# A change to a kernel

A Trainium2 kernel in raw Bass. Each change is traced through the code before it is run; then its result is given, and at the end why.

## The inputs

From the reference program:

~~~python
kernel_name = 'mk_flamingo_gated_d2_seqx_r2_9564f7'
~~~

The reference program's inputs, by name, type and shape:

~~~text
x: float32 [2, 1024, 512]
ctx_512: float32 [2, 2048, 256]
g_xattn: float32 [2]
g_ffn: float32 [2]
L0_xattn_Wk: float32 [512, 512]
L0_xattn_bk: float32 [512]
L0_xattn_Wq: float32 [512, 512]
L0_xattn_bq: float32 [512]
L0_xattn_Wv: float32 [512, 512]
L0_xattn_bv: float32 [512]
L0_xattn_Wck: float32 [256, 512]
L0_xattn_bck: float32 [512]
L0_xattn_Wcq: float32 [512, 512]
L0_xattn_bcq: float32 [512]
L0_xattn_Wcv: float32 [256, 512]
L0_xattn_bcv: float32 [512]
L0_xattn_Wp: float32 [512, 512]
L0_xattn_bp: float32 [512]
L0_ffn_Ws: float32 [512, 8]
L0_ffn_bs: float32 [8]
L0_ffn_W1: float32 [8, 512, 2048]
L0_ffn_b1: float32 [8, 2048]
L0_ffn_W2: float32 [8, 2048, 512]
L0_ffn_b2: float32 [8, 512]
L1_xattn_Wq: float32 [512, 512]
L1_xattn_bq: float32 [512]
L1_xattn_Wk: float32 [256, 512]
L1_xattn_bk: float32 [512]
L1_xattn_Wv: float32 [256, 512]
L1_xattn_bv: float32 [512]
L1_xattn_Wo: float32 [512, 512]
L1_xattn_bo: float32 [512]
L1_ffn_Wr: float32 [512, 8]
L1_ffn_W1: float32 [8, 512, 2048]
L1_ffn_b1: float32 [8, 2048]
L1_ffn_W2: float32 [8, 2048, 512]
L1_ffn_b2: float32 [8, 512]
~~~

## The kernel

This version passes the check below. Parts that the changes do not touch are left out, as marked.

~~~python
from contextlib import ExitStack
import concourse.bass as bass
import numpy as np
from concourse import mybir
F32 = mybir.dt.float32
F32R = mybir.dt.float32r
BF16 = mybir.dt.bfloat16
FP16 = mybir.dt.float16
I32 = mybir.dt.int32
ALU = mybir.AluOpType
ACT = mybir.ActivationFunctionType
AX = mybir.AxisListType
P = 128
B, T, D = 2, 1024, 512
TC, CC = 2048, 256
HEADS, HD = 16, 32
GH = P // HD
NG = HEADS // GH
UNITS = B * NG
BLK = 512
N = B * T
NTILE = N // P
E, F = 8, 2048
FT = F // P
SCALE = float(np.float32(1.0 / np.sqrt(HD)))
EPS = 1e-5
LOW = -1e30
DMA = 16
class Phase:
    def __init__(self, nc, name):
        self.nc, self.name, self.stack, self.sems = nc, name, ExitStack(), []
    def __enter__(self):
        self.stack.__enter__()
        return self
    def __exit__(self, *what):
        if self.sems and what[0] is None and self.name != "keep":
            numbers = sorted(s.num for s in self.sems)
            runs = [n for n in numbers if n - 1 not in numbers]
            for first, after in zip(runs, runs[1:] + [numbers[-1] + 1]):
                self.nc.all_engine_barrier(
                    sems_to_clear=range(first, max(n for n in numbers if n < after) + 1))
        return self.stack.__exit__(*what)
    def sb(self, name, shape, dtype=F32):
        return self.stack.enter_context(self.nc.sbuf_tensor(f"{self.name}_{name}", shape, dtype))
    def ps(self, name, shape=(P, BLK), dtype=F32):
        return self.stack.enter_context(self.nc.psum_tensor(f"{self.name}_{name}", list(shape), dtype))
    def sem(self, name):
        self.sems.append(self.stack.enter_context(self.nc.semaphore(f"{self.name}_{name}")))
        return self.sems[-1]
def constants(nc, keep, g_xattn, g_ffn):
# ... lines 51 to 56 left out
    with Phase(nc, "const") as ph:
# ... lines 58 to 60 left out
        filled, made, loaded, done, ends = (ph.sem(x) for x in ("filled", "made", "loaded", "done", "ends"))
        with nc.Block() as block:
            @block.sync
            def _(sp):
                sp.dma_start(c["gates"][:, 0:2], g_xattn.partition_broadcast(P)).then_inc(loaded, DMA)
                sp.dma_start(c["gates"][:, 2:4], g_ffn.partition_broadcast(P)).then_inc(loaded, DMA)
# ... lines 67 to 82 left out
            def _(dve):
                dve.wait_ge(made, 1)
                dve.tensor_copy(c["identr"][:, :], c["ident"][:, :])
                dve.tensor_copy(c["maskq"][:, :], tri[:, 0, :])
                dve.tensor_copy(c["maskk"][:, :], tri[:, 1, :])
                dve.tensor_copy(c["lowerb"][:, :], tri[:, 2, :])
                dve.tensor_copy(c["onesb"][:, :], c["onesf"][:, :])
                dve.tensor_copy(c["slot"][:, :], sloti[:, :]).then_inc(done, 1)
                dve.wait_ge(done, 1)
            @block.scalar
            def _(act):
                act.wait_ge(loaded, 2 * DMA)
                act.activation(c["tanhg"][:, :], c["gates"][:, :], ACT.Tanh).then_inc(ends, 1)
                act.wait_ge(ends, 1)
    return c
def project(nc, name, c, src, tokens, width, norm, rows_out, cols_out):
    C, NT, J = width // P, BLK // P, tokens // BLK
    units = 4 * (len(rows_out) + len(cols_out))
    n_rows = 4 * len(rows_out)
    RING = 4
    PAIRS = B * J // 2
    NORM_AT = 2 if units > 4 else 0
    TURN_AT = max(units // 2, 3)
    with Phase(nc, name) as ph:
# ... lines 107 to 131 left out
        before = [sum(stores[q] for q in range(k % RING, k, RING)) for k in range(units)]
        whole = [sum(stores[q] for q in range(s, units, RING)) for s in range(RING)]
        def loop(eng, body):
            with eng.Fori(0, PAIRS - 1) as i:
                for par in range(2):
                    body(i * 2 + par, par, False)
            for par in range(2):
                body(2 * PAIRS - 2 + par, par, par == 1)
        with nc.Block() as block:
# ... lines 141 to 175 left out
            def _(pool):
                pool.dma_start(xin[:, :, :], src[0:BLK, :].rearrange("(t p) d -> p t d", p=P)).then_inc(x_in, DMA)
                with pool.Fori(1, B * J) as i:
                    pool.wait_ge(x_used, i)
                    pool.sem_inc(x_asked, 1)
                    pool.dma_start(xin[:, :, :], src[bass.ds(i * BLK, BLK), :].rearrange("(t p) d -> p t d", p=P)
                                   ).then_inc(x_in, DMA)
            @block.tensor
            def _(pe):
                def turn_tokens(i):
                    pe.wait_ge(normed, i + 1)
                    for ch in range(C):
                        pe.wait_ge(xT_ready, i * C + (ch + 1))
                        for t in range(NT):
                            mm = pe.transpose(turn[ch % 2][:, t * P:(t + 1) * P], xn[:, t, ch * P:(ch + 1) * P],
                                              c["ident"][:, :])
                        mm.then_inc(turned, 1)
                def body(i, par, last):
                    pe.wait_ge(xT_ready, i * C + (C + 2))
                    for k in range(units):
                        if k == TURN_AT and not last:
                            turn_tokens(i + 1)
                        if k % 4 == 0:
# ... lines 199 to 218 left out
            def _(act):
                def deviation(i):
                    if norm:
                        act.wait_ge(var_ready, i + 1)
                        act.activation(std[:, :], mv[:, :, 1], ACT.Sqrt, bias=c["eps"][:, :]).then_inc(std_ready, 1)
                def turned_high(i, par, first=False):
                    for ch in range(C):
                        act.wait_ge(turned, i * C + (ch + 1))
                        if not first and ch == 0:
                            act.wait_ge(product, (i - 1) * units + 1)
                        act.activation(xH[par][:, ch, :], turn[ch % 2][:, :], ACT.Copy).then_inc(x_high, 1)
                def body(i, par, last):
                    for k in range(units):
                        if k == NORM_AT and not last:
                            deviation(i + 1)
                        if k == TURN_AT and not last:
                            turned_high(i + 1, 1 - par)
                        if k >= n_rows:
                            continue
                        act.wait_ge(product, i * units + (k + 2))
                        act.wait_ge(stored[k % RING], i * (DMA * whole[k % RING]) + (DMA * before[k] + 1))
                        act.activation(high[:, k % RING, :], bank[k % RING][:, :], ACT.Identity,
                                       bias=br[:, k // 4, k % 4:k % 4 + 1]).then_inc(split_high, 1)
# ... lines 242 to 250 left out
            def _(dve):
# ... lines 252 to 254 left out
                def prepare(i, first=False):
                    dve.wait_ge(x_in, i * DMA + DMA)
                    if norm:
# ... lines 258 to 265 left out
                        dve.wait_ge(std_ready, i + 1)
                        dve.reciprocal(rstd[:, :], std[:, :]).then_inc(chain, 1)
                        dve.wait_ge(chain, i * links + 2)
                        if not first:
                            dve.wait_ge(turned, i * C)
                        for t in range(NT):
                            op = dve.tensor_scalar(xn[:, t, :], xin[:, t, :], mv[:, t, 0:1], rstd[:, t:t + 1],
                                                   ALU.subtract, ALU.mult)
                        op.then_inc(normed, 1)
                        dve.wait_ge(normed, i + 1)
                        dve.sem_inc(x_used, 1)
                    else:
                        dve.sem_inc(normed, 1)
                def turned_low(i, par):
                    for ch in range(C):
                        dve.wait_ge(x_high, i * C + (ch + 1))
                        dve.tensor_tensor(xL[par][:, ch, :], turn[ch % 2][:, :], xH[par][:, ch, :].bitcast(F32),
                                          ALU.subtract).then_inc(xT_ready, 1)
                    if not norm:
                        dve.sem_inc(x_used, 1)
                def body(i, par, last):
                    rows = 0
                    for k in range(units):
                        if k == NORM_AT and not last:
                            prepare(i + 1)
                        if k == TURN_AT and not last:
                            turned_low(i + 1, 1 - par)
                        s = k % RING
                        if k < n_rows:
                            rows += 1
                            dve.wait_ge(split_high, i * n_rows + rows)
                            dve.scalar_tensor_tensor(out=lowp[:, s, :], in0=bank[s][:, :],
                                                     scalar=br[:, k // 4, k % 4:k % 4 + 1],
# ... lines 299 to 314 left out
QB = 256
STEP = 2
LEAD = 4
BUFS, TOPS, ROWS_DEEP = 2, 4, 10
class Unit:
    def __init__(self, keys, causal, q_src, k_src, v_src, y_dst, row):
        self.keys, self.causal, self.row = keys, causal, row
        self.q_src, self.k_src, self.v_src, self.y_dst = q_src, k_src, v_src, y_dst
class Job:
    def __init__(self, unit, u, qb, first):
# ... lines 325 to 332 left out
        self.groups = []
        for t in range(QB // P):
            n = (qb * (QB // P) + t + 1) * P if unit.causal else unit.keys
            self.parts = -(-n // BLK)
            for part in range(self.parts):
                cols = min(BLK, n - part * BLK)
                self.groups.append((t, part, cols, unit.causal and part == self.parts - 1))
        whole = [kb for kb, n0, masked in self.blocks if not masked]
        inner = [kb for kb in whole if kb < len(self.blocks) - 3]
        self.pooled = [kb for kb in inner if kb < 2 or kb % 2 == 0] if len(inner) > 2 else []
    def adds(self, step=None):
        below = [kb for kb in self.pooled if step is None or kb < step * STEP]
        return max(0, len(below) - 1)
class Plan:
    def __init__(self, units):
        self.units, self.jobs, n = units, [], 0
        for u, unit in enumerate(units):
            for qb in range(T // QB):
                self.jobs.append(Job(unit, u, qb, n))
                n += self.jobs[-1].steps
# ... lines 353 to 362 left out
        done = 0
        while done < len(due) and due[done] <= 0:
            self.place(done, -1)
            done += 1
        for m in range(n):
# ... lines 368 to 373 left out
            cols = 0
            while done < len(due) and self.free(done, m):
                j, g = self.groups[done]
                cols += self.jobs[j].groups[g][2]
                if need <= len(self.groups_at[m]) > 0 and cols > BLK:
                    break
                self.place(done, m)
# ... lines 381 to 394 left out
    def free(self, k, m):
        j = self.groups[k][0]
        job = self.jobs[j]
        if job.u >= BUFS and (len(self.unit_max_at) <= job.u - BUFS or m < self.unit_max_at[job.u - BUFS] + 5):
            return False
        if j >= ROWS_DEEP and m <= self.jobs[j - ROWS_DEEP].last:
            return False
        return j < TOPS or m > self.turns[j - TOPS]
    def place(self, k, m):
        self.groups_at[m].append(k)
        j = self.groups[k][0]
        if k + 1 < self.groups_before[j + 1]:
            return
        turn = -1 if m < 0 else m + 2
        if self.jobs[j].u >= BUFS:
            turn = max(turn, self.last_of[self.jobs[j].u - BUFS] + 2)
        assert turn < self.jobs[j].first
        self.turn_at[turn].append(j)
        self.turns.append(turn)
        self.max_at.append(m)
        if j + 1 == len(self.jobs) or self.jobs[j + 1].u > self.jobs[j].u:
            self.unit_max_at.append(m)
    def adds(self, m):
        done = sum(x.adds() for x in self.jobs if x.last < m)
        return done + sum(x.adds(m - x.first) for x in self.jobs if x.first < m <= x.last)
    def ends(self, m):
        j = self.job_of[m]
        return j if self.jobs[j].last == m else None
def attention(nc, name, c, units):
    plan = Plan(units)
    jobs, N_STEPS, N_JOBS = plan.jobs, plan.steps, len(plan.jobs)
    KEYS = max(u.keys for u in units)
    RING, SC, DEEP = 3, 3, 6
    ROWS = GH * QB // P
    with Phase(nc, name) as ph:
        KS = [ph.sb(f"keys{b}", [P, GH, KEYS], F32R) for b in range(BUFS)]
        QS = [ph.sb(f"queries{b}", [P, GH, T], F32R) for b in range(BUFS)]
        VS = [ph.sb(f"values{b}", [P, KEYS // P, P]) for b in range(BUFS)]
        KN = [ph.sb(f"keysn{b}", [P, KEYS], F32R) for b in range(BUFS)]
        QN = [ph.sb(f"queriesn{b}", [P, T], F32R) for b in range(BUFS)]
        probs = ph.sb("probs", [P, RING, STEP, GH, QB])
        psums = ph.sb("psums", [P, 2, GH, QB])
        parts = [ph.sb(f"parts{d}", [P, GH, QB // P, KEYS // BLK]) for d in range(ROWS_DEEP)]
        top = ph.sb("top", [P, TOPS, ROWS])
        topT = ph.sb("topT", [ROWS, TOPS, P], F32R)
        both = [ph.sb(f"both{d}", [P, 2, QB]) for d in range(DEEP)]
        den = [ph.sb(f"den{d}", [P, GH * QB // P]) for d in range(DEEP)]
        inv = [ph.sb(f"inv{d}", [P, GH * QB // P]) for d in range(DEEP)]
        over = [ph.sb(f"over{d}", [P, QB]) for d in range(DEEP)]
        y = [ph.sb(f"y{d}", [P, QB]) for d in range(DEEP)]
        rows = [nc.dram_tensor(f"{name}_rows{d}", (GH, QB), F32).ap() for d in range(DEEP)]
        sc = ph.ps("sc", (P, SC, BLK))
        mx = ph.ps("mx", (P, GH, BLK))
        acc = ph.ps("acc", (P, 2, QB))
        (scored, exped, valued, max_ready, max_read, top_ready, job_done, drained, inverted, normed, added,
         ones_set) = (ph.sem(x) for x in ("scored", "exped", "valued", "max_ready", "max_read", "top_ready",
                                          "job_done", "drained", "inverted", "normed", "added", "ones_set"))
        flat_in = [ph.sem(f"flat_in{b}") for b in range(BUFS)]
        stack_in = [ph.sem(f"stack_in{b}") for b in range(BUFS)]
        row_set = [ph.sem(f"row_set{d}") for d in range(ROWS_DEEP)]
        den_in, inv_out, over_in, y_out = ([ph.sem(f"{x}{d}") for d in range(DEEP)] for x in
                                           ("den_in", "inv_out", "over_in", "y_out"))
        FLAT, STACK, ROW = 2, 10, QB // P
        def load_flat(sp, u, piece):
            unit, b = units[u], u % BUFS
            if piece == 0:
                sp.dma_start(KN[b][:, 0:unit.keys].bitcast(F32), unit.k_src[unit.row, :, 0, :]).then_inc(flat_in[b], DMA)
            else:
                sp.dma_start(QN[b][:, :].bitcast(F32), unit.q_src[unit.row, :, 0, :]).then_inc(flat_in[b], DMA)
        def load_stack(sp, u, piece):
            unit, b = units[u], u % BUFS
            row, t = piece % 3, unit.keys // P // 4
            if piece < 3:
                half = (0, 1, 0)[row]
                sp.dma_start(KS[b][row * HD:(row + 1) * HD, :, 0:unit.keys].bitcast(F32),
                             unit.k_src[unit.row, :, half, :].rearrange("(h d) n -> d h n", d=HD)
                             ).then_inc(stack_in[b], DMA)
            elif piece < 6:
                half = (0, 0, 1)[row]
                sp.dma_start(QS[b][row * HD:(row + 1) * HD, :, :].bitcast(F32),
                             unit.q_src[unit.row, :, half, :].rearrange("(h d) n -> d h n", d=HD)
                             ).then_inc(stack_in[b], DMA)
            else:
                k0 = (piece - 6) * t
                sp.dma_start(VS[b][:, k0:k0 + t, :],
                             unit.v_src[unit.row, k0 * P:(k0 + t) * P, :].rearrange("(t p) f -> p t f", p=P)
                             ).then_inc(stack_in[b], DMA)
        with nc.Block() as block:
            @block.sync
            def _(sp):
                def set_row(j):
                    job = jobs[j]
                    sp.wait_ge(exped, plan.turn_item[j] + 1)
                    if job.u >= BUFS:
                        sp.wait_ge(valued, plan.last_of[job.u - BUFS] + 1)
                    q0 = job.qb * QB
                    for t in range(QB // P):
                        sp.dma_start(QS[job.u % BUFS][3 * HD:3 * HD + 1, :, q0 + t * P:q0 + (t + 1) * P].bitcast(F32),
                                     topT[t * GH:(t + 1) * GH, j % TOPS, :].bitcast(F32)
                                     ).then_inc(row_set[j % ROWS_DEEP], DMA)
                def take_den(j):
                    d = j % DEEP
                    sp.wait_ge(drained, j + 1)
                    sp.dma_start(den[d][:, :], both[d][0:P:HD, 1, :]).then_inc(den_in[d], DMA)
                def put_inv(j):
                    d = j % DEEP
                    sp.wait_ge(inverted, j + 1)
                    sp.dma_start(rows[d].rearrange("h (r q) -> (h r) q", r=HD), inv[d][:, :]).then_inc(inv_out[d], DMA)
                def take_over(j):
                    d = j % DEEP
                    sp.wait_ge(inv_out[d], DMA * (j // DEEP + 1))
                    sp.dma_start(over[d][:, :], rows[d].unsqueeze(1).to_broadcast([GH, HD, QB])
                                 ).then_inc(over_in[d], DMA)
                def store(j):
                    d, job = j % DEEP, jobs[j]
                    sp.wait_ge(normed, j + 1)
                    sp.dma_start(job.unit.y_dst[job.unit.row, :, job.qb * QB:(job.qb + 1) * QB], y[d][:, :]
                                 ).then_inc(y_out[d], DMA)
                for piece in range(FLAT):
                    load_flat(sp, 0, piece)
                for piece in range(STACK):
                    load_stack(sp, 0, piece)
                for piece in range(FLAT):
                    load_flat(sp, 1, piece)
                for j in plan.turn_at[-1]:
                    set_row(j)
                for piece in range(STACK):
                    load_stack(sp, 1, piece)
                for m in range(N_STEPS + 10):
                    for back, move in ((2, take_den), (5, put_inv), (6, take_over), (9, store)):
                        if 0 <= m - back < N_STEPS and plan.ends(m - back) is not None:
                            move(plan.ends(m - back))
                    for j in plan.turn_at.get(m, ()):
                        set_row(j)
                    for u in range(len(units) - BUFS):
                        piece = m - max(plan.unit_max_at[u], 0) - 1
                        if 0 <= piece < FLAT:
                            sp.wait_ge(max_ready, plan.unit_groups[u])
                            load_flat(sp, u + BUFS, piece)
                        for piece in range(2 * (m - plan.last_of[u] - 1), 2 * (m - plan.last_of[u])):
                            if 0 <= piece < STACK:
                                sp.wait_ge(valued, plan.last_of[u] + 1)
                                load_stack(sp, u + BUFS, piece)
                for d in range(DEEP):
                    sp.wait_ge(y_out[d], DMA * len(range(d, N_JOBS, DEEP)))
            @block.gpsimd
            def _(pool):
                for b in range(BUFS):
                    pool.memset(KS[b][3 * HD:3 * HD + 1, :, :].bitcast(F32), 1.0).then_inc(ones_set, 1)
                pool.wait_ge(ones_set, BUFS)
                def normalize(j):
                    d = j % DEEP
                    pool.wait_ge(over_in[d], DMA * (j // DEEP + 1))
                    if j >= DEEP:
                        pool.wait_ge(y_out[d], DMA * (j // DEEP))
                    pool.tensor_tensor(y[d][:, :], both[d][:, 0, :], over[d][:, :], ALU.mult).then_inc(normed, 1)
                for m in range(N_STEPS + 10):
                    if 0 <= m - 8 < N_STEPS and plan.ends(m - 8) is not None:
                        normalize(plan.ends(m - 8))
                    if m >= N_STEPS:
                        continue
                    j = plan.job_of[m]
                    job, s = jobs[j], m - jobs[j].first
                    here = [kb for kb in job.pooled if kb // STEP == s]
                    k = plan.adds(m)
                    ps = psums[:, j % 2, :, :]
                    for kb in here:
                        at = probs[:, m % RING, kb % STEP, :, :]
                        if kb == job.pooled[0]:
                            continue
                        pool.wait_ge(exped, plan.item[m, 2 * (kb % STEP) + 1] + 1)
                        if kb == job.pooled[1]:
                            if j >= 2:
                                pool.wait_ge(job_done, j - 1)
                            pool.tensor_tensor(ps, probs[:, m % RING, 0, :, :], at, ALU.add).then_inc(added, 1)
                        else:
                            pool.wait_ge(added, k)
                            pool.tensor_tensor(ps, ps, at, ALU.add).then_inc(added, 1)
                        k += 1
            @block.tensor
            def _(pe):
                def maxima(k):
                    j, g = plan.groups[k]
                    job, (t, part, cols, masked) = jobs[j], jobs[j].groups[g]
                    b = job.u % BUFS
                    if job.qb == 0 and g == 0:
                        pe.wait_ge(flat_in[b], FLAT * DMA * (job.u // BUFS + 1))
                    if k:
                        pe.wait_ge(max_read, k)
                    q0 = (job.qb * (QB // P) + t) * P
                    for h in range(GH):
                        rows_h = slice(h * HD, (h + 1) * HD)
                        mm = pe.matmul(mx[:, h, 0:cols], QN[b][rows_h, q0:q0 + P],
                                       KN[b][rows_h, part * BLK:part * BLK + cols], start=True, stop=True)
                    if masked:
                        for h in range(GH):
                            mm = pe.matmul(mx[:, h, cols - P:cols], c["identr"][:, :], c["maskq"][:, :],
                                           start=False, stop=True, skip_group_check=True)
                    mm.then_inc(max_ready, 1)
                def turn(j):
                    item = plan.turn_item[j]
                    pe.wait_ge(top_ready, j + 1)
                    if item >= SC:
                        pe.wait_ge(exped, item - SC + 1)
                    pe.transpose(sc[0:ROWS, item % SC, 0:P], top[:, j % TOPS, :], c["ident"][:, :]).then_inc(scored, 1)
                def scores(m, i):
                    j, item = plan.job_of[m], plan.item[m, i]
                    job = jobs[j]
                    b = job.u % BUFS
                    if m == job.first and i == 0:
                        if job.qb == 0:
                            pe.wait_ge(ones_set, min(job.u + 1, BUFS))
                            pe.wait_ge(stack_in[b], STACK * DMA * (job.u // BUFS + 1))
                        pe.wait_ge(row_set[j % ROWS_DEEP], ROW * DMA * (j // ROWS_DEEP + 1))
                    if item >= SC:
                        pe.wait_ge(exped, item - SC + 1)
                    kb, n0, masked = job.blocks[(m - job.first) * STEP + i // 2]
                    for half in range(2):
                        h = 2 * (i % 2) + half
                        out = sc[:, item % SC, half * QB:(half + 1) * QB]
                        mm = pe.matmul(out[:, n0:], KS[b][0:3 * HD + 1, h, kb * P:(kb + 1) * P],
                                       QS[b][0:3 * HD + 1, h, job.qb * QB + n0:(job.qb + 1) * QB], start=True, stop=True)
                        if masked:
                            mm = pe.matmul(out[:, n0:n0 + P], c["identr"][:, :], c["maskk"][:, :],
                                           start=False, stop=True, skip_group_check=True)
                    mm.then_inc(scored, 1)
                def values(m):
                    j = plan.job_of[m]
                    job = jobs[j]
                    b = job.u % BUFS
                    pe.wait_ge(exped, plan.item[m, 3] + 1)
                    if m == job.first and j:
                        pe.wait_ge(drained, j)
                    here = job.blocks[(m - job.first) * STEP:(m - job.first + 1) * STEP]
                    for i, (kb, n0, _) in enumerate(here):
                        for h in range(GH):
                            mm = pe.matmul(acc[h * HD:(h + 1) * HD, 0, n0:], VS[b][:, kb, h * HD:(h + 1) * HD],
                                           probs[:, m % RING, i, h, n0:], start=kb == 0,
                                           stop=kb == len(job.blocks) - 1, skip_group_check=True)
                    for i, (kb, n0, _) in enumerate(here):
                        if kb in job.pooled:
                            continue
                        for h in range(GH):
                            mm = pe.matmul(acc[h * HD:(h + 1) * HD, 1, n0:], c["onesf"][:, 0:HD],
                                           probs[:, m % RING, i, h, n0:], start=False, stop=False,
                                           skip_group_check=True)
                    mm.then_inc(valued, 1)
                    if m == job.last:
                        if job.pooled:
                            pe.wait_ge(added, plan.adds(m + 1))
                            for h in range(GH):
                                mm = pe.matmul(acc[h * HD:(h + 1) * HD, 1, :], c["onesf"][:, 0:HD],
                                               psums[:, j % 2, h, :], start=False, stop=True, skip_group_check=True)
                            mm.then_inc(job_done, 1)
                        else:
                            pe.wait_ge(valued, m + 1)
                            pe.sem_inc(job_done, 1)
                for k in plan.groups_at[-1]:
                    maxima(k)
                for j in plan.turn_at[-1]:
                    turn(j)
                for m in range(N_STEPS + 1):
                    if m < N_STEPS:
                        scores(m, 0)
                        scores(m, 1)
# ... lines 660 to 662 left out
                    if m:
                        values(m - 1)
                    if m < N_STEPS:
                        for j in plan.turn_at[m]:
                            turn(j)
                        scores(m, 3)
            @block.scalar
            def _(act):
                def turned(j):
                    item = plan.turn_item[j]
                    act.wait_ge(scored, item + 1)
                    if j >= TOPS:
                        act.wait_ge(row_set[(j - TOPS) % ROWS_DEEP], ROW * DMA * ((j - TOPS) // ROWS_DEEP + 1))
                    act.activation(topT[:, j % TOPS, :], sc[0:ROWS, item % SC, 0:P], ACT.Copy, scale=-1.0
                                   ).then_inc(exped, 1)
                def exponent(m, i):
                    job, item = jobs[plan.job_of[m]], plan.item[m, i]
                    _, n0, _ = job.blocks[(m - job.first) * STEP + i // 2]
                    if m >= RING and i == 0:
                        act.wait_ge(valued, m - RING + 1)
                        if plan.adds(m - RING + 1):
                            act.wait_ge(added, plan.adds(m - RING + 1))
                    act.wait_ge(scored, item + 1)
                    heads = slice(2 * (i % 2), 2 * (i % 2) + 2)
                    act.activation(probs[:, m % RING, i // 2, heads, n0:],
                                   sc[:, item % SC, :].rearrange("p (h q) -> p h q", q=QB)[:, :, n0:],
                                   ACT.Exp, scale=SCALE).then_inc(exped, 1)
                def drain(j):
                    d = j % DEEP
                    act.wait_ge(job_done, j + 1)
                    if j >= DEEP:
                        act.wait_ge(normed, j - DEEP + 1)
                    act.activation(both[d][:, :, :], acc[:, :, :], ACT.Copy).then_inc(drained, 1)
                for j in plan.turn_at[-1]:
                    turned(j)
                for m in range(N_STEPS + 1):
                    if m < N_STEPS:
                        for i in range(3):
                            exponent(m, i)
                    if m and plan.ends(m - 1) is not None:
                        drain(plan.ends(m - 1))
                    if m < N_STEPS:
                        for j in plan.turn_at[m]:
                            turned(j)
                        exponent(m, 3)
            @block.vector
            def _(dve):
                def reduce(k):
                    j, g = plan.groups[k]
                    t, part, cols, _ = jobs[j].groups[g]
                    dve.wait_ge(max_ready, k + 1)
                    dve.tensor_reduce(parts[j % ROWS_DEEP][:, :, t, part], mx[:, :, 0:cols], AX.X, ALU.max
                                      ).then_inc(max_read, 1)
                    if g == len(jobs[j].groups) - 1:
                        dve.wait_ge(max_read, k + 1)
                        if j >= TOPS:
                            dve.wait_ge(exped, plan.turn_item[j - TOPS] + 1)
                        dve.tensor_reduce(top[:, j % TOPS, :].rearrange("p (t h) -> p h t", h=GH),
                                          parts[j % ROWS_DEEP][:, :, :, 0:jobs[j].parts], AX.X, ALU.max
                                          ).then_inc(top_ready, 1)
                def invert(j):
                    d = j % DEEP
                    dve.wait_ge(den_in[d], DMA * (j // DEEP + 1))
                    if j >= DEEP:
                        dve.wait_ge(inv_out[d], DMA * (j // DEEP))
                    dve.reciprocal(inv[d][:, :], den[d][:, :]).then_inc(inverted, 1)
                for k in plan.groups_at[-1]:
                    reduce(k)
                for m in range(N_STEPS + 6):
                    if m < N_STEPS:
                        for k in plan.groups_at[m]:
                            reduce(k)
                    if 0 <= m - 5 < N_STEPS and plan.ends(m - 5) is not None:
                        invert(plan.ends(m - 5))
def out_stage(nc, name, c, yT, w_out, b_out, gate, res, dst, xn_dst, w_router, b_router, logits):
    C, NT, J = D // P, BLK // P, T // BLK
    with Phase(nc, name) as ph:
        wo = ph.sb("wo", [P, C, D])
        bo = ph.sb("bo", [P, D])
        wr = ph.sb("wr", [P, C, E])
        br = ph.sb("br", [P, E])
        yin = [ph.sb(f"yin{n}", [P, C, BLK]) for n in range(len(yT))]
        yt = ph.sb("yt", [P, C, BLK]) if len(yT) > 1 else yin[0]
        y_ready = ph.sem("y_ready")
        xres = ph.sb("xres", [P, NT, D])
        xnew = ph.sb("xnew", [P, NT, D])
        tmp = ph.sb("tmp", [P, NT, D])
        xn = ph.sb("xn", [P, NT, D])
        xT = ph.sb("xT", [P, C, BLK])
        stats = ph.sb("stats", [P, NT, 6])
        mv = ph.sb("mv", [P, NT, 2])
        std = ph.sb("std", [P, NT])
        rstd = ph.sb("rstd", [P, NT])
        bank = [ph.ps(f"bank{n}") for n in range(4)]
        turn = [ph.ps(f"turn{n}") for n in range(2)]
        lg = ph.ps("lg", (P, NT, E))
        (weights, y_in, res_in, used, product, sum_ready, stats_ready, var_ready, std_ready, rstd_ready, xn_ready,
         turned, xT_ready, routed, copied, x_stored, xn_stored, cleared) = (
            ph.sem(x) for x in ("weights", "y_in", "res_in", "used", "product", "sum_ready", "stats_ready",
                                "var_ready", "std_ready", "rstd_ready", "xn_ready", "turned", "xT_ready", "routed",
                                "copied", "x_stored", "xn_stored", "cleared"))
        banks_read = ph.sem("banks_read")
        n_weights = 4 if b_router is not None else 3
        BLOCKS = B * J
        with nc.Block() as block:
            @block.sync
            def _(sp):
                sp.dma_start(wo[:, :, :], w_out.rearrange("(c p) n -> p c n", p=P)).then_inc(weights, DMA)
                sp.dma_start(bo[:, :], b_out.partition_broadcast(P)).then_inc(weights, DMA)
                sp.dma_start(wr[:, :, :], w_router.rearrange("(c p) n -> p c n", p=P)).then_inc(weights, DMA)
                if b_router is not None:
                    sp.dma_start(br[:, :], b_router.partition_broadcast(P)).then_inc(weights, DMA)
                def rows(tensor, i):
                    return tensor[i * BLK:(i + 1) * BLK, :].rearrange("(t p) d -> p t d", p=P)
                for i in range(BLOCKS + 1):
                    if i < BLOCKS:
# ... lines 779 to 787 left out
                        if i > 0:
                            sp.wait_ge(sum_ready, i)
                        sp.dma_start(xres[:, :, :], rows(res, i)).then_inc(res_in, DMA)
                    if i > 0:
                        sp.wait_ge(sum_ready, i)
                        sp.dma_start(rows(dst, i - 1), xnew[:, :, :]).then_inc(x_stored, DMA)
                        sp.wait_ge(xn_ready, i)
                        sp.dma_start(rows(xn_dst, i - 1), xn[:, :, :]).then_inc(xn_stored, DMA)
                sp.wait_ge(x_stored, DMA * BLOCKS)
                sp.wait_ge(xn_stored, DMA * BLOCKS)
            @block.tensor
            def _(pe):
                pe.wait_ge(weights, DMA * n_weights)
                def products(i, first=False):
                    if len(yT) > 1:
                        pe.wait_ge(y_ready, i + 1)
                    else:
                        pe.wait_ge(y_in, i * DMA + DMA)
                    if not first:
                        pe.wait_ge(banks_read, i)
                    for t in range(NT):
                        for ch in range(C):
                            mm = pe.matmul(bank[t][:, :], yt[:, ch, t * P:(t + 1) * P], wo[:, ch, :],
                                           start=ch == 0, stop=ch == C - 1)
                        mm.then_inc(product, 1)
# ... lines 813 to 833 left out
            def _(act):
                with act.Fori(0, BLOCKS) as i:
                    act.wait_ge(var_ready, i + 1)
                    act.activation(std[:, :], mv[:, :, 1], ACT.Sqrt, bias=c["eps"][:, :]).then_inc(std_ready, 1)
            @block.vector
            def _(dve):
                dve.sem_inc(xT_ready, 2)
                dve.sem_inc(copied, 1)
                if b_router is None:
                    dve.memset(br[:, :], 0.0).then_inc(cleared, 1)
                    dve.wait_ge(cleared, 1)
                dve.wait_ge(weights, DMA * n_weights)
                def add_heads(i, first=False):
                    if len(yT) > 1:
                        dve.wait_ge(y_in, i * (len(yT) * DMA) + len(yT) * DMA)
                        if not first:
                            dve.wait_ge(product, i * NT)
                        dve.tensor_tensor(yt[:, :, :], yin[0][:, :, :], yin[1][:, :, :], ALU.add
                                          ).then_inc(y_ready, 1)
                def add_bias(i):
                    for t in range(NT):
                        dve.wait_ge(product, i * NT + t + 1)
                        op = dve.tensor_tensor(tmp[:, t, :], bank[t][:, :], bo[:, :], ALU.add)
                    op.then_inc(banks_read, 1)
                def residual_and_norm(i, first=False):
                    dve.wait_ge(banks_read, i + 1)
                    dve.wait_ge(res_in, i * DMA + DMA)
                    if not first:
                        dve.wait_ge(x_stored, i * DMA)
                    dve.scalar_tensor_tensor(out=xnew[:, :, :], in0=tmp[:, :, :], scalar=gate, in1=xres[:, :, :],
                                             op0=ALU.mult, op1=ALU.add).then_inc(sum_ready, 1)
                    dve.wait_ge(sum_ready, i + 1)
                    for t in range(NT):
# ... lines 867 to 873 left out
                    dve.wait_ge(std_ready, i + 1)
                    dve.reciprocal(rstd[:, :], std[:, :]).then_inc(rstd_ready, 1)
                    dve.wait_ge(rstd_ready, i + 1)
                    if not first:
                        dve.wait_ge(xn_stored, i * DMA)
                    for t in range(NT):
                        op = dve.tensor_scalar(xn[:, t, :], xnew[:, t, :], mv[:, t, 0:1], rstd[:, t:t + 1],
                                               ALU.subtract, ALU.mult)
                    op.then_inc(xn_ready, 1)
                def copy_turned(i):
                    for ch in range(C):
                        dve.wait_ge(turned, i * C - C + ch + 1)
                        dve.tensor_copy(xT[:, ch, :], turn[ch % 2][:, :]).then_inc(xT_ready, 1)
                    dve.wait_ge(routed, i)
                    dve.tensor_tensor(logits[:, bass.ds(i * NT - NT, NT), :], lg[:, :, :],
                                      br[:, :].unsqueeze(1).to_broadcast([P, NT, E]), ALU.add).then_inc(copied, 1)
                add_heads(0, True)
                add_bias(0)
# ... lines 892 to 903 left out
def route(nc, name, c, logits, k, gate, index, weight):
    ST = k // P
    NV = 5
    ROUNDS = 15
    with Phase(nc, name) as ph:
# ... lines 909 to 912 left out
        red = ph.sb("red", [P, NTILE])
        inv = ph.sb("inv", [P, NTILE])
        count = ph.sb("count", [P, 4, E], BF16)
        above = ph.sb("above", [P, 4, NTILE, E], BF16)
# ... lines 917 to 932 left out
        chain, counted, summed, expd, hot_ready, hot_used, numbered, max_off = (
            ph.sem(x) for x in ("chain", "counted", "summed", "expd", "hot_ready", "hot_used", "numbered", "max_off"))
        def over_tokens(tile):
            return tile.unsqueeze(1).to_broadcast([P, NTILE, E])
        def over_experts(tile):
            return tile.unsqueeze(2).to_broadcast([P, NTILE, E])
        with nc.Block() as block:
            @block.gpsimd
            def _(pool):
                pool.iota(digit[:, :, :], pattern=[[1, 4], [0, E]], base=0, channel_multiplier=0)
                pool.iota(tok[:, 0, :], pattern=[[0, NTILE]], base=0, channel_multiplier=1)
                pool.iota(tok[:, 1, :], pattern=[[1, NTILE]], base=0, channel_multiplier=0).then_inc(numbered, 1)
            @block.scalar
            def _(act):
                act.wait_ge(max_off, 1)
                act.activation(prob[:, :, :], rest[:, :, :], ACT.Exp).then_inc(expd, 1)
# ... lines 949 to 973 left out
                def link(op):
                    links[0] += 1
                    op.then_inc(chain, 1)
                    dve.wait_ge(chain, links[0])
# ... lines 978 to 1009 left out
                def ranks(mask, n):
                    dve.tensor_copy(maskb[:, :, :], mask[:, :, :]).then_inc(counted, 1)
                    dve.wait_ge(summed, ROUNDS + 2 + n)
                    link(dve.tensor_copy(scan[0][:, :, :], col[:, :, :]))
                    at, by = 0, 1
                    while by < NTILE:
                        old, new = scan[at], scan[1 - at]
                        dve.tensor_copy(new[:, 0:by, :], old[:, 0:by, :])
                        link(dve.tensor_tensor(new[:, by:, :], old[:, by:, :], old[:, 0:NTILE - by, :], ALU.add))
                        at, by = 1 - at, 2 * by
                    link(dve.tensor_tensor(scan[1 - at][:, :, :], scan[at][:, :, :], col[:, :, :], ALU.subtract))
                    link(dve.tensor_tensor(pos[:, :, :], scan[1 - at][:, :, :], pre[:, :, :], ALU.add))
# ... lines 1022 to 1050 left out
def experts(nc, name, c, xn, acc, index, weight, k, w1, b1, w2, b2, gelu):
    ST, C = k // P, D // P
    UP = 2 if ST > 2 else 4
    PART = 4
    HALF = FT // PART
    CHUNKS = 2 * HALF
    RING, GF = 4, 2 * BLK // k
    AHEAD = RING - 1
    TURNS = {HALF + 1: range(0, C // 2), HALF + 2: range(C // 2, C)}
    with Phase(nc, name) as ph:
# ... lines 1061 to 1087 left out
        def each(eng, body):
            with eng.Fori(0, E - 1) as e:
                body(e, False)
            body(E - 1, True)
        def ahead(e, m, last):
            if m + AHEAD < CHUNKS:
                return e, m + AHEAD
            return (None, None) if last else (e + 1, m + AHEAD - CHUNKS)
        with nc.Block() as block:
# ... lines 1097 to 1115 left out
            def _(pool):
                pool.sem_inc(added, 1)
                def gather(e, first=False):
                    if not first:
                        pool.wait_ge(turned, e * C)
                    pool.wait_ge(idx_ready, e + 1)
                    pool.sem_inc(asked, 1)
                    for st in range(ST):
                        pool.indirect_dma_start(xg[:, st, :], None, xn,
                                                bass.IndirectOffsetOnAxis(ap=idx[:, st:st + 1], axis=0),
                                                compute_op=ALU.bypass).then_inc(gathered, DMA)
                def body(e, last):
                    if not last:
                        gather(e + 1)
                    for st in range(ST):
                        pool.wait_ge(y_ready, e * ST + (st + 1))
                        pool.sem_inc(asked, 1)
                        pool.indirect_dma_start(acc, bass.IndirectOffsetOnAxis(ap=idx_out[:, st:st + 1], axis=0),
                                                yo[:, st, :], None, compute_op=ALU.add).then_inc(scattered, DMA)
                        pool.wait_ge(scattered, e * (ST * DMA) + (st + 1) * DMA)
                        pool.sem_inc(added, 1)
# ... lines 1137 to 1140 left out
                def turn_tokens(e, chs=range(C)):
                    pe.wait_ge(gathered, e * (ST * DMA) + ST * DMA)
                    for ch in chs:
                        pe.wait_ge(xT_ready, e * C + (ch + 1))
                        for st in range(ST):
                            mm = pe.transpose(turn[ch % 2][:, st * P:(st + 1) * P], xg[:, st, ch * P:(ch + 1) * P],
                                              c["ident"][:, :])
                        mm.then_inc(turned, 1)
# ... lines 1149 to 1192 left out
                def split_high(e, m):
                    act.wait_ge(raw_in[m % RING], e * (CHUNKS // RING * DMA) + (m // RING + 1) * DMA)
                    if m >= RING:
                        act.wait_ge(raised, e * FT + (m - RING + 1) * PART)
                    elif m < HALF - 1:
                        act.wait_ge(lowered, e * (HALF - 1) + (m + 1))
                    else:
                        act.wait_ge(summed, e * ST + 1)
                    act.activation(wH[:, m % RING, :], raw[:, m % RING, :], ACT.Copy).then_inc(high_made, 1)
                def turned_high(e, chs=range(C), first=False):
                    for ch in chs:
                        act.wait_ge(turned, e * C + (ch + 1))
                        if ch == 0 and not first:
                            act.wait_ge(raised, e * FT)
                        act.activation(xH[:, ch, :], turn[ch % 2][:, 0:k], ACT.Copy).then_inc(x_high, 1)
# ... lines 1208 to 1227 left out
            def _(dve):
# ... lines 1229 to 1232 left out
                def take_index(e, first=False):
                    if not first:
                        dve.wait_ge(gathered, e * (ST * DMA))
                    dve.tensor_copy(idx[:, :], index[:, bass.ds(e, 1), :].rearrange("p e s -> p (e s)")
                                    ).then_inc(idx_ready, 1)
                def split_low(e, m):
                    dve.wait_ge(high_made, e * CHUNKS + (m + 1))
                    dve.tensor_tensor(wL[:, m % RING, :], raw[:, m % RING, :], wH[:, m % RING, :].bitcast(F32),
                                      ALU.subtract).then_inc(low_made, 1)
                def turned_low(e, chs=range(C)):
                    for ch in chs:
                        dve.wait_ge(x_high, e * C + (ch + 1))
                        dve.tensor_tensor(xL[:, ch, :], turn[ch % 2][:, 0:k], xH[:, ch, :].bitcast(F32),
                                          ALU.subtract).then_inc(xT_ready, 1)
                def body(e, last):
                    for m in range(CHUNKS):
# ... lines 1249 to 1253 left out
                        if m == HALF:
                            dve.wait_ge(added, e * ST + 1)
                            dve.tensor_copy(idx_out[:, :],
                                            index[:, bass.ds(e, 1), :].rearrange("p e s -> p (e s)"))
# ... lines 1258 to 1281 left out
def program(nc, x, ctx_512, g_xattn, g_ffn, L0_xattn_Wk, L0_xattn_bk, L0_xattn_Wq, L0_xattn_bq, L0_xattn_Wv,
# ... lines 1283 to 1289 left out
    def scratch(name, *shape):
        return nc.dram_tensor(name, shape, F32).ap()
# ... lines 1292 to 1326 left out
INPUTS = ['x', 'ctx_512', 'g_xattn', 'g_ffn', 'L0_xattn_Wk', 'L0_xattn_bk', 'L0_xattn_Wq', 'L0_xattn_bq',
# ... lines 1328 to 1332 left out
def kernel(**inputs):
# ... lines 1334 to 1339 left out
    for name in INPUTS:
        a = _np.ascontiguousarray(inputs[name])
        arrays[f"in_{name}_dram"] = a
        args.append(nc.dram_tensor(f"in_{name}_dram", a.shape, _mybir.dt.from_np(a.dtype),
                                   kind="ExternalInput").ap())
    args.append(nc.dram_tensor("out_0_dram", (B, T, D), _mybir.dt.float32, kind="ExternalOutput").ap())
# ... lines 1346 to 1349 left out
~~~

## The check

Each version is built for the chip and then run in the instruction-level simulator with its race detector on. The run must end, and the outputs must be finite and agree with the reference within bounds. A version can fail by a data race, a semaphore race, a deadlock, NaN or inf, wrong values, a read of memory that it has not written, or a refusal by the build. The simulator fills memory that was never written with NaN and refuses most reads of bytes that still belong to an earlier tile. The race detector takes semaphore waits and drains, with what follows from them, as order. Queue order serves between TensorE's matmuls and transposes, except in the row-tile case below; on another engine it does not order a compute instruction's write after an earlier compute instruction's read, whatever the distance. It also counts as data races, when nothing orders them, two engines on one PSUM bank and 32-partition quadrant, reads included; two matmuls from different row tiles of one tiling mode into one bank and quadrant; and two Pool instructions in which different Q7 cores both read or both write the same 16 partitions, the cores being counted from each operand's start partition. A wait on an engine's compute instruction covers its earlier compute instructions. Most reads of SBUF or PSUM bytes last written under another tensor's name are refused, padding included.

## Change 1, to the kernel above

~~~diff
--- before.py
+++ after.py
@@ -438,11 +438,8 @@
         top = ph.sb("top", [P, TOPS, ROWS])
         topT = ph.sb("topT", [ROWS, TOPS, P], F32R)
         both = [ph.sb(f"both{d}", [P, 2, QB]) for d in range(DEEP)]
-        den = [ph.sb(f"den{d}", [P, GH * QB // P]) for d in range(DEEP)]
-        inv = [ph.sb(f"inv{d}", [P, GH * QB // P]) for d in range(DEEP)]
-        over = [ph.sb(f"over{d}", [P, QB]) for d in range(DEEP)]
+        inv = [ph.sb(f"inv{d}", [P, QB]) for d in range(DEEP)]
         y = [ph.sb(f"y{d}", [P, QB]) for d in range(DEEP)]
-        rows = [nc.dram_tensor(f"{name}_rows{d}", (GH, QB), F32).ap() for d in range(DEEP)]
         sc = ph.ps("sc", (P, SC, BLK))
         mx = ph.ps("mx", (P, GH, BLK))
         acc = ph.ps("acc", (P, 2, QB))
@@ -452,9 +449,8 @@
         flat_in = [ph.sem(f"flat_in{b}") for b in range(BUFS)]
         stack_in = [ph.sem(f"stack_in{b}") for b in range(BUFS)]
         row_set = [ph.sem(f"row_set{d}") for d in range(ROWS_DEEP)]
-        den_in, inv_out, over_in, y_out = ([ph.sem(f"{x}{d}") for d in range(DEEP)] for x in
-                                           ("den_in", "inv_out", "over_in", "y_out"))
-        FLAT, STACK, ROW = 2, 10, QB // P
+        y_out = [ph.sem(f"y_out{d}") for d in range(DEEP)]
+        FLAT, STACK, ROW, PIECES = 2, 10, QB // P, 4
         def load_flat(sp, u, piece):
             unit, b = units[u], u % BUFS
             if piece == 0:
@@ -492,19 +488,6 @@
                         sp.dma_start(QS[job.u % BUFS][3 * HD:3 * HD + 1, :, q0 + t * P:q0 + (t + 1) * P].bitcast(F32),
                                      topT[t * GH:(t + 1) * GH, j % TOPS, :].bitcast(F32)
                                      ).then_inc(row_set[j % ROWS_DEEP], DMA)
-                def take_den(j):
-                    d = j % DEEP
-                    sp.wait_ge(drained, j + 1)
-                    sp.dma_start(den[d][:, :], both[d][0:P:HD, 1, :]).then_inc(den_in[d], DMA)
-                def put_inv(j):
-                    d = j % DEEP
-                    sp.wait_ge(inverted, j + 1)
-                    sp.dma_start(rows[d].rearrange("h (r q) -> (h r) q", r=HD), inv[d][:, :]).then_inc(inv_out[d], DMA)
-                def take_over(j):
-                    d = j % DEEP
-                    sp.wait_ge(inv_out[d], DMA * (j // DEEP + 1))
-                    sp.dma_start(over[d][:, :], rows[d].unsqueeze(1).to_broadcast([GH, HD, QB])
-                                 ).then_inc(over_in[d], DMA)
                 def store(j):
                     d, job = j % DEEP, jobs[j]
                     sp.wait_ge(normed, j + 1)
@@ -520,10 +503,9 @@
                     set_row(j)
                 for piece in range(STACK):
                     load_stack(sp, 1, piece)
-                for m in range(N_STEPS + 10):
-                    for back, move in ((2, take_den), (5, put_inv), (6, take_over), (9, store)):
-                        if 0 <= m - back < N_STEPS and plan.ends(m - back) is not None:
-                            move(plan.ends(m - back))
+                for m in range(N_STEPS + 8):
+                    if 0 <= m - 7 < N_STEPS and plan.ends(m - 7) is not None:
+                        store(plan.ends(m - 7))
                     for j in plan.turn_at.get(m, ()):
                         set_row(j)
                     for u in range(len(units) - BUFS):
@@ -544,13 +526,13 @@
                 pool.wait_ge(ones_set, BUFS)
                 def normalize(j):
                     d = j % DEEP
-                    pool.wait_ge(over_in[d], DMA * (j // DEEP + 1))
+                    pool.wait_ge(inverted, PIECES * (j + 1))
                     if j >= DEEP:
                         pool.wait_ge(y_out[d], DMA * (j // DEEP))
-                    pool.tensor_tensor(y[d][:, :], both[d][:, 0, :], over[d][:, :], ALU.mult).then_inc(normed, 1)
-                for m in range(N_STEPS + 10):
-                    if 0 <= m - 8 < N_STEPS and plan.ends(m - 8) is not None:
-                        normalize(plan.ends(m - 8))
+                    pool.tensor_tensor(y[d][:, :], both[d][:, 0, :], inv[d][:, :], ALU.mult).then_inc(normed, 1)
+                for m in range(N_STEPS + 8):
+                    if 0 <= m - 6 < N_STEPS and plan.ends(m - 6) is not None:
+                        normalize(plan.ends(m - 6))
                     if m >= N_STEPS:
                         continue
                     j = plan.job_of[m]
@@ -720,20 +702,24 @@
                         dve.tensor_reduce(top[:, j % TOPS, :].rearrange("p (t h) -> p h t", h=GH),
                                           parts[j % ROWS_DEEP][:, :, :, 0:jobs[j].parts], AX.X, ALU.max
                                           ).then_inc(top_ready, 1)
-                def invert(j):
+                def invert(j, piece):
                     d = j % DEEP
-                    dve.wait_ge(den_in[d], DMA * (j // DEEP + 1))
-                    if j >= DEEP:
-                        dve.wait_ge(inv_out[d], DMA * (j // DEEP))
-                    dve.reciprocal(inv[d][:, :], den[d][:, :]).then_inc(inverted, 1)
+                    if piece == 0:
+                        dve.wait_ge(drained, j + 1)
+                        if j >= DEEP:
+                            dve.wait_ge(normed, j - DEEP + 1)
+                    q0 = piece * QB // PIECES
+                    dve.reciprocal(inv[d][:, q0:q0 + QB // PIECES], both[d][:, 1, q0:q0 + QB // PIECES]
+                                   ).then_inc(inverted, 1)
                 for k in plan.groups_at[-1]:
                     reduce(k)
                 for m in range(N_STEPS + 6):
                     if m < N_STEPS:
                         for k in plan.groups_at[m]:
                             reduce(k)
-                    if 0 <= m - 5 < N_STEPS and plan.ends(m - 5) is not None:
-                        invert(plan.ends(m - 5))
+                    for piece in range(PIECES):
+                        if 0 <= m - 2 - piece < N_STEPS and plan.ends(m - 2 - piece) is not None:
+                            invert(plan.ends(m - 2 - piece), piece)
 def out_stage(nc, name, c, yT, w_out, b_out, gate, res, dst, xn_dst, w_router, b_router, logits):
     C, NT, J = D // P, BLK // P, T // BLK
     with Phase(nc, name) as ph:
~~~

### Trace

1. The diff, in order.
 - Buffers: `den`, `over` and DRAM `rows` go. `inv[d]` grows from [P, 8] to [P, 256]. PSUM is untouched.
 - Semaphores: `den_in`, `inv_out`, `over_in` go, `y_out` stays, and `PIECES = 4` appears.
 - Sync: `take_den`, `put_inv`, `take_over` go. `store` moves from step end+9 to end+7, and the loop runs to N_STEPS+8.
 - Pool: `normalize` waits `inverted >= PIECES * (j + 1)`, reads `inv[d]`, and moves to end+6.
 - Vector: `invert(j, piece)` does 64 columns per call, at steps end+2 to end+5. Its waits are `drained` and `normed`, both at piece 0.

2. Does `both[d][:, 1, :]` hold the denominator on all 128 partitions, where only `both[d][0:P:HD, 1, :]` was read before? The matmuls write `acc[h * HD:(h + 1) * HD, 1, ...]` from `c["onesf"][:, 0:HD]`, 32 columns. The slice is named for ones and passed as the summing operand, and each output row of a head receives one column of it. Row 0 of each head was the one replicated before, and with a ones matrix all 32 rows carry the same sum. The fill of `onesf` is in the lines left out of `constants`. `drain` copies `acc[:, :, :]` whole. The layout agrees with the old broadcast of one row over HD partitions.

3. Operands and space. The reciprocal reads SBUF fp32 [128, 64] and writes SBUF fp32 [128, 64], legal on Vector. Pool reads two SBUF tiles and writes `y`, with no PSUM operand. Per d the change is -32 (`den`), -32+1024 (`inv`), -1024 (`over`) bytes, so 64 bytes less. The piece starts 0, 64, 128, 192 cover 256 columns. No fault in shape.

4. Reuse of `inv[d]` and `both[d]`. For j = 6, piece 0 waits `normed >= 1`, which is job 0's multiply, the last reader of `inv[0]`. The drain of job 6 waits the same count before rewriting `both[0]`. Job 0's reciprocals also read `both[0]`, and the `normed` wait covers them only if `normed` implies that all four pieces are finished. That depends on the count in `normalize`.

5. What does `inverted >= 4 * (j + 1)` mean? It means job j is complete only if no piece of job j+1 increments before job j's piece 3. The calls are placed by step: piece p of a job ending at step e runs at m = e + 2 + p. Job j+1 puts piece 0 at its own end + 2. The order holds only when the ends are at least 4 apart, since at equal m piece 0 precedes piece 3 in `for piece in range(PIECES)`; a gap of exactly 3 already puts the later job first.

6. What gaps occur? The step count is partly left out of `Job.__init__`, but `scores` takes `job.blocks[(m - job.first) * STEP + i // 2]` with 128-column blocks and STEP = 2. For a causal unit, `n = (qb * (QB // P) + t + 1) * P` gives 256, 512, 768, 1024 keys for qb 0 to 3. That is 2, 4, 6, 8 blocks and 1, 2, 3, 4 steps. A cross unit with 2048 keys has 16 blocks and 8 steps, so its gaps are safe. `Plan.__init__` appends the four qb of a unit one after the other, so each causal unit has gaps 2, 3, 4 inside it, however the units are ordered. The unit list is in lines left out of `program`, but the masks `maskq`, `maskk` and `unit.causal` serve causal units.

7. Run for a causal unit first, jobs A, B, C, D ending at steps 0, 2, 5, 9.
 - m=2: A0, count 1. m=3: A1, count 2.
 - m=4: B0 then A2, counts 3 and 4.
 - m=5: B1 then A3, counts 5 and 6.
 - m=6: B2, count 7. m=7: C0 then B3, counts 8 and 9.
 - m=8: C1, 10. m=9: C2, 11. m=10: C3, 12.
 `normalize(A)` waits for 4, met by A2, while A3 (columns 192:256 of `inv[0]`) is the sixth increment. `normalize(B)` waits for 8, met by C0, with B3 the ninth. `normalize(C)` waits for 12, exact. If another causal unit follows, its first job ends at 10 and takes counts before D2 and D3.
 A causal unit placed after others has the same lag within it: the total before it is a multiple of 4 or is still lagging, never ahead.

8. Could something else order A3 before Pool's read? Pool's waits before `normalize(A)` at m=6 are `ones_set` and, for job C (pooled blocks 0, 1, 2), `exped` of steps 3 and 4 and `added`. `exped` descends from `scored`, `row_set` and `top_ready`, and from `max_read` through PE. Vector issues A3 only after the reduces of m=5. Job C's row was turned before its first step 3 (`assert turn < self.jobs[j].first`), so the Vector work behind it precedes A3. `y_out` is not waited on for j < 6. Nothing covers A3. Pool reads `inv[0][:, 192:256]` while the Vector write of it is unordered. Vector has the reduces of m=5, B1 and possibly waits in between, so the read can really come first, on bytes not yet written.

9. Is it a semaphore race instead? All increments of `inverted` come from Vector reciprocals, a strict FIFO queue per the Trainium skill's TensorE page, so the count values are met in one order. The wait is deterministic, it only means the wrong instruction. The consequence is the unordered data access.

10. Hang check. The last job ends at N-1: piece 3 at N+4 (range to N+5), normalize at N+5, store at N+6, both inside N+8. The total of `inverted` is 4 x N_JOBS, so the last wait is met. Vector at end+2 waits `drained`, produced at ACT step end+1. That drain waits `normed` of six jobs back, at least 13 steps earlier for causal jobs, so its Pool step end+6 is long reached. `max_ready` is signalled by PE in the same step order. No cycle shows.

11. Weighing. The count fault is in the wait of `normalize` and hits jobs A and B of any causal unit. Reading unwritten `inv` bytes (NaN, or refused) is a timing-dependent companion of the same fault, as are wrong values later when a slot holds an older reciprocal. The missing order between the Vector write of piece 3 and the Pool multiply exists on every schedule. The forecast is a data race on `inv`.

Verdict before the run: it fails with a data race (chance of passing: 4 in 100).

### Result

The version read memory that it had not written, or went out of bounds.

~~~text
RuntimeError: Attempt to read data for sbuf tensor attn0_inv0 (id: 102) accessed memory that's partially uninitialized
~~~

## Trying a fix

Steps 5 to 8 found this: `attn0_inv0` is `inv[0]` of phase `attn0`, and its unwritten part is likely columns 192:256, from A3. The repair must tie each count of `inverted` to the last piece of one job, since those pieces run in job order.

~~~diff
--- before.py
+++ after.py
@@ -527,5 +527,5 @@
                 def normalize(j):
                     d = j % DEEP
-                    pool.wait_ge(inverted, PIECES * (j + 1))
+                    pool.wait_ge(inverted, j + 1)
                     if j >= DEEP:
                         pool.wait_ge(y_out[d], DMA * (j // DEEP))
@@ -710,6 +710,7 @@
                             dve.wait_ge(normed, j - DEEP + 1)
                     q0 = piece * QB // PIECES
-                    dve.reciprocal(inv[d][:, q0:q0 + QB // PIECES], both[d][:, 1, q0:q0 + QB // PIECES]
-                                   ).then_inc(inverted, 1)
+                    op = dve.reciprocal(inv[d][:, q0:q0 + QB // PIECES], both[d][:, 1, q0:q0 + QB // PIECES])
+                    if piece == PIECES - 1:
+                        op.then_inc(inverted, 1)
                 for k in plan.groups_at[-1]:
                     reduce(k)
~~~

Piece 3 of each job runs at its end + 5, so these increments come in job order, and a wait on one covers the job's earlier pieces. `normed` then again protects `inv[d]` and `both[d]`. The total becomes N_JOBS, which matches the last wait. Pool at end + 6 now waits for Vector at end + 5, and no cycle shows. The remaining risk is a fault in left-out lines that the stop at `attn0_inv0` hid. Chance of passing: 92 in 100.

The patched version passed the check.

The run confirms the repair in the simulator (the patched version was not run on a chip). The patch cures the fault: one increment of `inverted` now stands for one finished job. The change keeps its four pieces and its path without DRAM. Pool gives up nothing it could safely use, since it reads all 256 columns. The two hunks rest on each other and were not tested apart. The try's "must" is too strong: a counter per slot, waited for with `PIECES * (j // DEEP + 1)`, would also tell the jobs apart.

## Why change 1 failed

The deciding rule comes from the code: a total on a shared counter stands for the increment that reaches it, so `PIECES * (j + 1)` stands for all of job j only if no later job adds to it before job j's last piece. Pieces of neighbouring jobs that end at most 3 steps apart interleave, but their last pieces do not.

Before the change one `inverted` increment per job, waited for with `sp.wait_ge(inverted, j + 1)`, kept this rule. Pool was then held by `over_in[d]`, a counter of the slot's own.

A chip could give wrong values too: the page "Trainium Architecture — The Big Picture" of the Trainium skill says that engines synchronize only through semaphores, so Pool could multiply by old bytes.

The trace in hindsight. The cause was reached in steps 5 to 8. Step 11 chose the wrong kind of failure. Step 8 had already found that "the read can really come first, on bytes not yet written", yet step 11 called this a "timing-dependent companion" and ranked the missing order first. Its ground was that the missing order exists on every schedule, which does not settle which check reports first. With a causal unit first, the printed order places the reduces of step 5 and job 1's piece 1 between the fourth increment and job 0's piece 3, and no earlier job has filled `inv[0]`, so a prompt Pool reads unwritten bytes. An early read of a first-use slot meets the unwritten-memory check, as the result shows. The unit list and the step counts are in lines left out; that `inv0` is the tensor named means that job 1 ended at most 3 steps after job 0, which fits a causal unit put first.

Step 7 is incomplete on a following causal unit. Its first job ends at 10, so its piece 0 is issued at m=12, where `for piece in range(PIECES)` puts it before D1 as well. Its piece 1 then makes count 16 at m=13, before D2, so job D is hit too, and step 11's "jobs A and B" is too narrow there. Step 6's "its gaps are safe" fails where a causal unit follows the cross unit: the causal unit's first job ends one step after the cross unit's last job, so its piece 1 makes that last job's total before the last job's piece 2, and that job is hit too. The counts for A, B and C stand on recount. Step 8's list of Pool's waits omits `pool.wait_ge(job_done, j - 1)`, which job C reaches with the value 1; it follows TensorE's work on job A and does not cover A3, so the conclusion stands. The patched version supplies the missing order, and with it the unwritten read goes.

To carry over. When one completion is split into several increments spread over later steps, list the increments in issue order across neighbouring jobs and check which one meets each shared total. If the slot is on its first use, ask whether the early read lands on bytes never written.
